# A change to a kernel

A Trainium2 kernel in raw Bass. Each change is traced through the code before it is run; then its result is given, and at the end why.

## The inputs

From the reference program:

~~~python
kernel_name = 'mk_vit_tower_cls_d1_tok_img512_r4_8c1fb7'
~~~

The reference program's inputs, by name, type and shape:

~~~text
x: float32 [32, 1, 128, 128]
cls_tok: float32 [1, 1, 128]
L0_tok_W1_w: float32 [128, 256]
L0_tok_W1_b: float32 [128]
L0_tok_W1_sw: float32 [128, 256]
L0_tok_W1_sb: float32 [128]
L0_tok_W2_w: float32 [128, 256]
L0_tok_W2_b: float32 [128]
L0_tok_W2_sw: float32 [128, 256]
L0_tok_W2_sb: float32 [128]
L0_tok_W3_w: float32 [128, 128]
L0_tok_W3_b: float32 [128]
L0_tok_eps_in1: float32 [256]
L0_tok_eps_out1: float32 [128]
L0_tok_eps_in2: float32 [256]
L0_tok_eps_out2: float32 [128]
L0_attn_Wq: float32 [128, 128]
L0_attn_bq: float32 [128]
L0_attn_Wk: float32 [128, 128]
L0_attn_bk: float32 [128]
L0_attn_Wv: float32 [128, 128]
L0_attn_bv: float32 [128]
L0_attn_Wo: float32 [128, 128]
L0_attn_bo: float32 [128]
L0_attn_rel_k: float32 [137, 16]
L0_attn_rel_v: float32 [137, 16]
L0_ffn_Wr: float32 [8, 128]
L0_ffn_br: float32 [8]
L0_ffn_W1: float32 [8, 128, 256]
L0_ffn_b1: float32 [8, 256]
L0_ffn_W2: float32 [8, 256, 128]
L0_ffn_b2: float32 [8, 128]
~~~

## The kernel

This version passes the check below. Parts that the changes do not touch are left out, as marked.

~~~python
from contextlib import ExitStack
import numpy as np
import concourse.bass as bass
from concourse import mybir
ALU = mybir.AluOpType
ACT = mybir.ActivationFunctionType
AX_X = mybir.AxisListType.X
F32 = mybir.dt.float32
F32R = mybir.dt.float32r
P = 128
IMG = 32
NPATCH = 64
PAIRS = IMG // 2
TOK = IMG * NPATCH
C = 128
PIX = 256
H, HD = 8, 16
PJ = H // 2
QC = NPATCH + 1
E = 8
FH = 256
BLK = 512
NBLK = TOK // BLK
TPB = BLK // P
MAX_REL = 68
SCALE = 1.0 / float(np.sqrt(C))
EPS = 1e-5
ALL = TOK + IMG
NT = PAIRS + 1
FB = ALL // 5
K_ID, K_PE, K_E8, K_VM, K_E8T = 0, 128, 256, 384, 512
K_PM, K_HP, K_KP, K_PR, K_PRIO = 640, 644, 646, 648, 664
K_ALL = 672
V_B1, V_SB1, V_EO1, V_B2, V_SB2, V_EO2, V_BQ, V_BK, V_BV, V_FB1 = 0, 1, 2, 3, 4, 5, 6, 7, 8, 9
NVEC = V_FB1 + E * FH // P
# ... lines 36 to 42 stand in the diff
    c = np.arange(P)[None, :]
    k = np.zeros((P, K_ALL), np.float32)
    k[:, K_ID:K_ID + P] = p == c
    pos = np.arange(NPATCH, dtype=np.float32)[:, None]
    div = np.exp(np.arange(0, C, 2, dtype=np.float32) * np.float32(-np.log(10000.0) / C))
    ang = pos * div
    pe = np.stack([np.sin(ang), np.cos(ang)], axis=-1).reshape(NPATCH, C)
    k[:, K_PE:K_PE + C] = np.concatenate([pe, pe], axis=0)
    k[:, K_E8:K_E8 + P] = p // HD == c % H
    k[:, K_VM:K_VM + P] = p % 2 == (c // HD) % 2
    k[:, K_E8T:K_E8T + P] = p % H == c // HD
    k[:, K_PM:K_PM + PJ] = p // 32 == np.arange(PJ)
    k[:, K_HP:K_HP + 2] = (p // HD) % 2 == np.arange(2)
    k[:, K_KP:K_KP + 2] = p % 2 == np.arange(2)
    k[:, K_PR:K_PR + PAIRS] = p // H == np.arange(PAIRS)
    k[:, K_PRIO:K_PRIO + E] = E - np.arange(E)[None, :]
    return k
def vit_kernel(nc, consts, x, cls_tok, W1_w, W1_b, W1_sw, W1_sb, W2_w, W2_b, W2_sw, W2_sb, W3_w, W3_b,
               eps_in1, eps_out1, eps_in2, eps_out2, Wq, bq, Wk, bk, Wv, bv, Wo, bo, rel_k, rel_v,
               Wr, br, fW1, fb1, fW2, fb2, out):
    with ExitStack() as ctx:
# ... lines 64 to 67 left out
        bank = [ctx.enter_context(nc.psum_tensor(f"bank{i}", [P, 512], F32)) for i in range(8)]
        kc = sb("kc", K_ALL)
        ident = kc[:, K_ID:K_ID + P]
        region_c = sb("region_c", PJ * IMG * QC)
        PT = region_c[:, :].rearrange("p (j b q) -> p j b q", j=PJ, b=IMG)
# ... lines 73 to 76 left out
        QP = region_d[:, 0:PJ * TOK].rearrange("p (j b q) -> p j b q", j=PJ, b=IMG)
        QPf = region_d[:, 0:PJ * TOK].rearrange("p (j t) -> p j t", j=PJ)
        HB = region_d[:, :].rearrange("p (u s t) -> p u s t", u=2, s=2)
        pc_rep = region_d[:, 0:TOK].rearrange("p (r h d) -> p r h d", r=PAIRS, h=H)
# ... lines 81 to 85 left out
        rvd = region_d[:, 3072:3072 + QC * HD].rearrange("p (q d) -> p q d", q=QC)
# ... lines 87 to 96 left out
        OT = xnT
        OTc = sb("OTc", IMG)
        vbd = sb("vbd", IMG * C)
        VBD = vbd[:, :].rearrange("p (b c) -> p b c", b=IMG)
        RVBD = sb("RVBD", QC * 32)
        RV = RVBD[:, :].rearrange("p (q s d) -> p q s d", q=QC, s=2)
# ... lines 103 to 135 left out
        clsv = sb("clsv", 8)
        kcq = sb("kcq", NPATCH)
        vcq = sb("vcq", NPATCH)
        Sc = sb("Sc", PAIRS * H)
        Sct = sb("Sct", PAIRS * H)
        cx = sb("cx", 2 * QC)
        p0d = sb("p0d", 4 * NPATCH)
        sml = sb("sml", 16)
        p0x = sb("p0x", IMG)
        ptt = sb("ptt", NPATCH)
# ... lines 146 to 149 left out
        nSc = sb("nSc", PAIRS * H)
        PcA = sb("PcA", PAIRS * H)
# ... lines 152 to 160 left out
        A2 = region_a[:, :].rearrange("p (j b q) -> p j b q", j=PJ, b=IMG)
# ... lines 162 to 170 left out
        names = """d_const d_rows d_bias d_w1 d_w2 d_x0 d_x1 d_x2 d_small d_rel d_rvd d_attn d_ffn d_fw1 d_out w1hi_ok w1_split xlo_ok xhi_ok
        vec_ps vecs_ok eo_act ei_act feo_ok wn_ok wnT_ps wnT_okA wnT_ok cls_n misc_ps misc_ok nb_ok
        d_cls d_w3 xperm_ok xT_ps xT_evA xT_evD g_ps gate_ok tmin_ok tanh_ok m_ok in_ps xi_ok y_ps h0_ok ve_ok rstd_ok
        xn_ok xnT_ps xnT_ok xnTd_ok q_ps k_ps v_ps QT_ok KT_ok QP_ok KM_ok VBD_ok cls_ps clsv_ok
        a2_ps a2_evA a2_evD kcq_ok tc_ok ua_ok uc_ok tcT_ps tc_red c0_ps cx_ok cexp_ok p0d_ok p0T_ps ptc_ok
        pc_m ve_c rstd_c
        s1_ps st_ok s_ps top_ok e_ok r_ok pn_ok pc_ok pt_ps pt_ok w1_ps w1_ev
# ... lines 178 to 181 left out
        S = {n: sem(n) for n in names}
# ... lines 183 to 193 left out
        def _(sp_):
# ... lines 195 to 204 left out
            for i, w in enumerate((Wq, Wk, Wv, Wo)):
                sp_.dma_start(wqkvo[:, i * C:(i + 1) * C], w).then_inc(S["d_attn"], 16)
            for par in range(2):
                src = bass.AP(tensor=rel_v.tensor, offset=rel_v.offset + 5 * HD, ap=[[HD, NPATCH], [1, QC * HD]])
                sp_.dma_start(region_d[par:P:2, 3072:3072 + QC * HD], src).then_inc(S["d_rvd"], 16)
            sp_.wait_ge(S["st_ok"], PAIRS)
# ... lines 211 to 214 left out
            for g in range(5):
                sp_.wait_ge(S["acc_ok"], 5 + 5 * (E - 1) + g + 1)
                if g < 4:
                    for b2 in range(2):
                        sp_.dma_start(ov[b2, 1:QC, 4 * g:4 * g + 4, :],
                                      acc[64 * b2:64 * b2 + 64, 4 * g:4 * g + 4, :]).then_inc(S["d_out"], 16)
                else:
                    sp_.dma_start(out[:, 0, :], acc[0:IMG, PAIRS, :]).then_inc(S["d_out"], 16)
            sp_.wait_ge(S["d_out"], 16 * 9)
        @block.gpsimd
        def _(pool):
# ... lines 226 to 247 left out
            bb = [P, BLK // NPATCH, NPATCH]
# ... lines 249 to 252 left out
            def deviation(n):
                pool.wait_ge(S["ve_ok"], n + 1)
                g.tensor_tensor(rstd[:, n * TPB:(n + 1) * TPB], ve[:, n * TPB:(n + 1) * TPB], mhalf[:, :],
                                ALU.pow).then_inc(S["rstd_ok"], 1)
            def queries(n):
                b = slice(n * BLK, (n + 1) * BLK)
                pool.wait_ge(S["QT_ok"], n + 1)
                g.tensor_tensor(QPf[:, 0, b], QT[:, b], kc[:, K_PM:K_PM + 1].to_broadcast([P, BLK]), ALU.mult)\
                    .then_inc(S["QP0_ok"], 1)
                if n == 0:
                    pool.wait_ge(S["kcq_ok"], 1)
                g.tensor_tensor(tc_[:, b].rearrange("p (b q) -> p b q", q=NPATCH),
                                QT[:, b].rearrange("p (b q) -> p b q", q=NPATCH),
# ... lines 266 to 273 stand in the diff
            deviation(3)
            for n in range(NBLK):
                queries(n)
            for n in range(NBLK):
                b = slice(n * BLK, (n + 1) * BLK)
                pool.wait_ge(S["KM_ok"], n + 1)
                kt = KT[:, b].rearrange("p (b q) -> p b q", q=NPATCH)
                g.tensor_tensor(kt, kt, relkT[:, 65:129].unsqueeze(1).to_broadcast(bb), ALU.add)\
                    .then_inc(S["ua_ok"], 1)
            pool.wait_ge(S["d_small"], 64)
            for n in range(NBLK):
                hv = h0[:, n * BLK:(n + 1) * BLK].rearrange("p (t c) -> p t c", c=C)
                ins = g.tensor_tensor(hv, hv, bob[:, :].unsqueeze(1).to_broadcast([P, TPB, C]), ALU.add)
            ins.then_inc(S["h0o_ok"], 1)
            for p in range(PAIRS):
                pool.wait_ge(S["r_ok"], p + 1)
                e_, r_ = SP[p % 4], rsum[:, 8 * (p % 2):8 * (p % 2) + 8]
                ev = e_[:, 0:512].rearrange("p (j k s) -> p j k s", j=PJ, s=2)
                rv = r_.rearrange("p (j s) -> p j s", j=PJ).unsqueeze(2).to_broadcast([P, PJ, NPATCH, 2])
# ... lines 293 to 296 left out
            def low(n):
                b = slice(n * BLK, n * BLK + (BLK if n < NBLK else IMG))
# ... lines 299 to 301 left out
            for n in range(5):
                m = P if n < NBLK else IMG
                w = TPB if n < NBLK else 1
# ... lines 305 to 312 left out
        def _(act):
            a = nc.scalar
            link = chain(act, "act_c")
            a.dma_start(kc[:, :], consts).then_inc(S["d_const"], 16)
# ... lines 317 to 319 left out
            def evac_xT(t):
# ... lines 321 to 323 left out
                a.activation(dst, bank[t % 2][:, :].rearrange("p (j m) -> p m j", j=4), ACT.Copy)\
                    .then_inc(S["xT_evA"], 1)
            def softplus(n):
# ... lines 327 to 330 left out
                a.activation(gate[:, b], bank[4 + n % 2][:, :], ACT.Identity, bias=nb[:, 0:1])\
                    .then_inc(S["gate_ok"], 1)
# ... lines 333 to 350 left out
            a.activation(wnT[:, 0:256], bank[3][:, 0:256], ACT.Copy).then_inc(S["wnT_okA"], 1)
# ... lines 352 to 359 left out
            a.activation(misc[:, :], bank[2][:, 128:128 + M_ALL], ACT.Copy).then_inc(S["misc_ok"], 1)
# ... lines 361 to 366 left out
            def evac_xn(n):
                b = slice(n * BLK, (n + 1) * BLK)
                act.wait_ge(S["xnT_ps"], n + 1)
                a.activation(xnT[:, b], bank[2 + n % 2][:, :], ACT.Copy).then_inc(S["xnT_ok"], 1)
                a.activation(xnTd[:, b, :], bank[2 + n % 2][:, :].unsqueeze(2).to_broadcast([P, BLK, 2]),
                             ACT.Copy).then_inc(S["xnTd_ok"], 1)
            def evac_qk(n):
                b = slice(n * BLK, (n + 1) * BLK)
                act.wait_ge(S["q_ps"], n + 1)
                a.activation(QT[:, b], bank[6][:, :], ACT.Identity, bias=vecs[:, V_BQ:V_BQ + 1])\
                    .then_inc(S["QT_ok"], 1)
# ... lines 378 to 383 stand in the diff
                    for s in range(2):
                        last = a.activation(
                            VBD[:, 4 * u:4 * u + 4, :].rearrange("p b (j s d) -> p (b j) s d", s=2, d=HD)[:, :, s],
# ... lines 387 to 400 stand in the diff
                a.activation(A2[:, :, :, 8 * i:8 * i + 4].rearrange("p j b q -> p (j b) q"),
                             bank[(2 * i) % 4][:, :].rearrange("p (q m) -> p m q", q=4), ACT.Copy)\
                    .then_inc(S["a2_evA"], 1)
                if i % 2 == 1:
                    n = i // 2
# ... lines 406 to 413 stand in the diff
                    p = i - 1
                    act.wait_ge(S["top_ok"], p + 1)
                    if p >= 4:
                        act.wait_ge(S["pt_ps"], p - 3)
                        act.wait_ge(S["pc_ok"], p - 3)
                    if p >= 2:
                        act.wait_ge(S["r_ok"], p - 1)
                    o = 8 * (p % 2)
                    a.activation(SP[p % 4][:, 512:520], SP[p % 4][:, 512:520], ACT.Exp)
                    src = bank[2 + p % 2][:, :].rearrange("p (j k s) -> p j s k", j=PJ, s=2)
                    dst = SP[p % 4][:, 0:512].rearrange("p (j k s) -> p j s k", j=PJ, s=2)
                    for h in range(H):
# ... lines 426 to 439 stand in the diff
                act.wait_ge(S["x2T_ps"], n + 1)
                a.activation(x_hi[:, n * BLK:n * BLK + m], bank[7][:, 0:m], ACT.Copy).then_inc(S["xhi_ok"], 1)
                a.activation(xn2T[:, n * BLK:n * BLK + m], bank[7][:, 0:m], ACT.Copy).then_inc(S["x2T_ok"], 1)
            def gelu(i):
                e, s, blk = i // 10, i % 2, (i // 2) % 5
                act.wait_ge(S["h_ps"], i + 1)
                if e >= 2 and i % 10 == 0:
                    act.wait_ge(S["y2_ps"], 5 * (e - 1))
                v = V_FB1 + 2 * e + s
                a.activation(HB[:, e % 2, s, blk * FB:(blk + 1) * FB], bank[i % 4][:, 0:FB], ACT.Gelu,
                             bias=vecs[:, v:v + 1]).then_inc(S["gelu_ok"], 1)
# ... lines 451 to 460 left out
            for n in range(5):
                m = BLK if n < NBLK else IMG
                act.wait_ge(S["cT_ps"], n + 1)
                a.activation(combT[0:E, n * BLK:n * BLK + m], bank[4 + n % 4][0:E, 0:m], ACT.Copy)\
# ... lines 465 to 468 left out
        def _(dve):
# ... lines 470 to 489 left out
            def clamp(n):
                b = slice(n * BLK, (n + 1) * BLK)
                dve.wait_ge(S["g_ps"], n + 1)
                v.tensor_scalar(sp[:, b], bank[4 + n % 2][:, :], nb[:, 0:1], 30.0, ALU.add, ALU.min).then_inc(S["tmin_ok"], 1)
# ... lines 494 to 521 left out
            dve.wait_ge(S["rstd_c"], 1)
            link(v.tensor_copy(sml[0:1, 0:1], clsn[0:1, 2:3]))
            v.tensor_scalar(clsn[0:1, :], clsr[0:1, :], mv[0:1, 0:1], sml[0:1, 0:1], ALU.subtract, ALU.mult)\
                .then_inc(S["cls_n"], 1)
            clamp(0)
            evac_xT(5)
            clamp(1)
            evac_xT(7)
            dve.wait_ge(S["d_rvd"], 32)
            for s in range(2):
                v.tensor_scalar(RV[:, :, s, :], rvd, kc[:, K_KP + s:K_KP + s + 1], None, ALU.mult)
                if s == 0:
# ... lines 534 to 540 stand in the diff
                dve.wait_ge(S["m_ok"], n + 1)
                v.scalar_tensor_tensor(xi[:, b], bank[IN_BANKS[n]][:, :], nb[:, 1:2], gate[:, b], op0=ALU.add,
                                       op1=ALU.mult).then_inc(S["xi_ok"], 1)
            def embed(n):
                b = slice(n * BLK, (n + 1) * BLK)
                dve.wait_ge(S["y_ps"], n + 1)
                v.tensor_tensor(h0[:, b].rearrange("p (t c) -> p t c", c=C),
                                bank[Y_BANKS[n]][:, :].rearrange("p (t c) -> p t c", c=C),
                                posb[:, :].unsqueeze(1).to_broadcast([P, TPB, C]), ALU.add)\
                    .then_inc(S["h0_ok"], 1)
                dve.wait_ge(S["h0_ok"], n + 1)
                moments(h0, n, TPB, P, "ve_ok")
# ... lines 553 to 571 left out
            def masked_queries(n):
                b = slice(n * BLK, (n + 1) * BLK)
                dve.wait_ge(S["QT_ok"], n + 1)
                for j in range(1, PJ):
                    last = v.tensor_scalar(QPf[:, j, b], QT[:, b], kc[:, K_PM + j:K_PM + j + 1], None, ALU.mult)
                last.then_inc(S["QP_ok"], 1)
            def masked_keys(n):
                b = slice(n * BLK, (n + 1) * BLK)
                dve.wait_ge(S["KT_ok"], n + 1)
                for s in range(2):
                    last = v.tensor_scalar(KM[:, b, s], KT[:, b], kc[:, K_HP + s:K_HP + s + 1], None, ALU.mult)
                last.then_inc(S["KM_ok"], 1)
# ... lines 584 to 591 stand in the diff
                    .then_inc(S["relkb_ok"], 1)
            dve.wait_ge(S["cls_ps"], 1)
            link(v.tensor_tensor(clsv[:, 0:2], bank[2][:, CLS:CLS + 2], vecs[:, V_BQ:V_BK + 1], ALU.add))
            link(v.tensor_copy(clsv[:, 2:3], bank[2][:, CLS + 2:CLS + 3]))
            link(v.tensor_tensor(clsv[:, 3:4], clsv[:, 1:2], relkT[:, 64:65], ALU.add))
            link(v.tensor_tensor(clsv[:, 4:5], clsv[:, 3:4], clsv[:, 0:1], ALU.mult))
            v.tensor_tensor(clsv[:, 5:6], clsv[:, 2:3], relvT[:, 64:65], ALU.add).then_inc(S["clsv_ok"], 1)
# ... lines 599 to 615 stand in the diff
                dve.wait_ge(S["tcT_ps"], g + 1)
                dst = (Sc if g < 4 else Sct)[:, (g % 4) * 32:(g % 4) * 32 + 32]
                v.tensor_reduce(dst, bank[4 + g % 4][:, :].rearrange("p (m d) -> p m d", d=HD), axis=AX_X,
                                op=ALU.add).then_inc(S["tc_red"], 1)
            for i in range(8):
                if i < 4:
                    masked_keys(i)
                dve.wait_ge(S["a2_ps"], 2 * i + 2)
                v.tensor_copy(A2[:, :, :, 8 * i + 4:8 * i + 8].rearrange("p j b q -> p (j b) q"),
                              bank[(2 * i + 1) % 4][:, :].rearrange("p (q m) -> p m q", q=4))\
# ... lines 626 to 633 stand in the diff
                if p >= 2:
                    dve.wait_ge(S["s_ps"], p - 1)
                v.tensor_tensor(ST[p % 2].rearrange("p (j m) -> p j m", j=PJ),
                                bank[p % 2][:, :].rearrange("p (j m) -> p j m", j=PJ),
                                A2[:, :, 2 * p:2 * p + 2, :].rearrange("p j b q -> p j (b q)"), ALU.add)\
                    .then_inc(S["st_ok"], 1)
            def softmax(p, r, new):
                if r is not None:
                    q = slice(8 * (r % 2), 8 * (r % 2) + 8)
                    dve.wait_ge(S["e_ok"], r + 1)
                    total = mark(v.tensor_tensor(esum[:, q], esum[:, q], SP[r % 4][:, 512:520], ALU.add))
                if p is not None:
                    o = slice(8 * (p % 2), 8 * (p % 2) + 8)
                    dve.wait_ge(S["s_ps"], p + 1)
                    most = mark(v.tensor_reduce(top[:, o].rearrange("p (j s) -> p j s", j=PJ),
                                                bank[2 + p % 2][:, :].rearrange("p (j k s) -> p j s k", j=PJ, s=2),
# ... lines 650 to 662 left out
                    add(new)
                if p is not None:
                    after(most)
                    if p >= 4:
                        dve.wait_ge(S["pc_ok"], p - 3)
                    v.tensor_tensor(SP[p % 4][:, 512:520], ntop[:, o], nSc[:, p * H:(p + 1) * H], ALU.subtract)\
                        .then_inc(S["top_ok"], 1)
            def probs(p):
                dve.wait_ge(S["pt_ps"], p + 1)
                v.tensor_copy(PT[:, :, 2 * p:2 * p + 2, 0:NPATCH],
                              bank[4 + p % 2][:, :].rearrange("p (j b q) -> p j b q", j=PJ, b=2)).then_inc(S["pt_ok"], 1)
            cv = cx[:, :].rearrange("p (b k) -> p b k", b=2)
# ... lines 675 to 682 stand in the diff
                v.tensor_scalar(cv[:, :, NPATCH], m2, -1.0, c00, ALU.mult, ALU.add).then_inc(S["cx_ok"], 1)
            def class_probs():
                dve.wait_ge(S["cexp_ok"], 1)
                link(v.tensor_reduce(r2, cv, axis=AX_X, op=ALU.add))
                link(v.reciprocal(sml[:, 8:10], r2))
                v.tensor_tensor(p0d[:, :].rearrange("p (b k s) -> p b k s", b=2, s=2),
                                cv[:, :, 0:NPATCH].unsqueeze(3).to_broadcast([P, 2, NPATCH, 2]),
                                sml[:, 8:10].unsqueeze(2).unsqueeze(3).to_broadcast([P, 2, NPATCH, 2]), ALU.mult)
                link(v.tensor_tensor(sml[:, 10:12], cv[:, :, NPATCH], sml[:, 8:10], ALU.mult))
                v.tensor_tensor(p0x[:, :].rearrange("p (r b) -> p r b", b=2),
                                kc[:, K_PR:K_PR + PAIRS].unsqueeze(2).to_broadcast([P, PAIRS, 2]),
                                sml[:, 10:12].unsqueeze(1).to_broadcast([P, PAIRS, 2]), ALU.mult)\
                    .then_inc(S["p0d_ok"], 1)
# ... lines 696 to 702 stand in the diff
                                                  pv[:, :, :, 0], kc[:, K_KP:K_KP + 1], tv, op0=ALU.mult,
                                                  op1=ALU.add)
                    if b2 == 0:
# ... lines 706 to 722 stand in the diff
                                     PcA[:, 32 * n:32 * n + 32].unsqueeze(2).to_broadcast([P, 32, HD]))
                last.then_inc(S["rep_ok"], 1)
            dve.wait_ge(S["w1_ev"], 8)
            for n in range(NBLK):
                b = slice(n * BLK, (n + 1) * BLK)
                dve.wait_ge(S["pcT_ps"], n + 1)
                if n:
                    dve.wait_ge(S["pc_m"], n)
                v.tensor_tensor(tmpx[:, :].rearrange("p (b q) -> p b q", q=NPATCH),
                                bank[5 + n % 3][:, :].rearrange("p (b q) -> p b q", q=NPATCH),
                                vcq[:, :].unsqueeze(1).to_broadcast([P, 8, NPATCH]), ALU.mult)\
                    .then_inc(S["pcx_ok"], 1)
                dve.wait_ge(S["pcx_ok"], n + 1)
                v.tensor_tensor(OT[:, b], OT[:, b], tmpx[:, :], ALU.add).then_inc(S["pc_m"], 1)
            dve.wait_ge(S["d_fw1"], 16)
            v.tensor_copy(w1_hi[:, :], w1_sb[:, :]).then_inc(S["w1hi_ok"], 1)
            dve.wait_ge(S["pc_m"], NBLK)
            ov = OT[:, :].rearrange("p (b q) -> p b q", q=NPATCH)
# ... lines 741 to 746 left out
            link(v.scalar_tensor_tensor(OTc[:, :], bank[4][:, 0:IMG], vecs[:, V_BV:V_BV + 1], OTc[:, :],
                                        op0=ALU.add, op1=ALU.add))
            v.scalar_tensor_tensor(OTc[:, :], bank[4][:, IMG:2 * IMG], clsv[:, 5:6], OTc[:, :], op0=ALU.mult,
# ... lines 750 to 752 left out
            link(v.memset(lg[:, PAIRS * E:NT * E], 0.0))
            def residual(n):
                if n < NBLK:
# ... lines 756 to 763 left out
            def norm2(n):
                full = n < NBLK
# ... lines 766 to 779 left out
            prio = kc[:, K_PRIO:K_PRIO + E].unsqueeze(1).to_broadcast(full)
# ... lines 781 to 784 left out
            v.tensor_tensor(lv[:, 0:PAIRS, :], lp[:, 0:PAIRS, :],
                            brb[:, :].unsqueeze(1).to_broadcast([P, PAIRS, E]), ALU.add)
            link(v.tensor_tensor(lv[0:IMG, PAIRS, :], lp[0:IMG, PAIRS, :], brb[0:IMG, :], ALU.add))
# ... lines 788 to 806 left out
            for g in range(5):
                dve.wait_ge(S["base_ps"], g + 1)
                if g < NBLK:
# ... lines 810 to 815 left out
            for e in range(E):
                for g in range(5):
# ... lines 818 to 820 left out
                    for i in range(4 if g < 4 else 1):
                        t = 4 * g + i
                        m = P if t < PAIRS else IMG
# ... lines 824 to 828 left out
        def _(pe):
            t_ = nc.tensor
            def mm(o, l, r, start=True, stop=True):
                return t_.matmul(o, l, r, start=start, stop=stop)
            def patches(t):
# ... lines 834 to 837 left out
                for j in range(4):
                    src = (2 * s + r) * 1024 + (4 * jh + j) * P
                    last = t_.transpose(bank[t % 2][:, j * P:(j + 1) * P], xperm[:, src:src + P], ident)
                last.then_inc(S["xT_ps"], 1)
            def embed1(w, n):
                b = slice(n * BLK, (n + 1) * BLK)
                if n >= 2 and w == 0:
                    pe.wait_ge(S["gate_ok"], n - 1)
                    pe.wait_ge(S["tmin_ok"], n - 1)
                if w == 0 and n % 2 == 0:
                    pe.wait_ge(S["xT_evA"], n + 2)
                    pe.wait_ge(S["xT_evD"], n + 2)
                o = bank[4 + n % 2] if w == 0 else bank[IN_BANKS[n]]
                mm(o[:, :], WnT[:, w, 0, :], xT[:, 0, b], True, False)
                mm(o[:, :], WnT[:, w, 1, :], xT[:, 1, b], False, True)\
                    .then_inc(S["g_ps" if w == 0 else "in_ps"], 1)
            def keep_warm(times):
                for _ in range(times):
                    mm(bank[7][:, 0:P], ident, ident)
# ... lines 857 to 862 left out
            t_.transpose(bank[2][:, 0:NVEC], rows[0:NVEC, :], ident[0:NVEC, 0:NVEC]).then_inc(S["vec_ps"], 1)
# ... lines 864 to 866 left out
            for w in range(2):
# ... lines 868 to 870 left out
                for r in range(2):
                    last = t_.transpose(bank[3][:, (2 * w + r) * P:(2 * w + r + 1) * P],
                                        wn[:, w, r * P:(r + 1) * P], ident)
                last.then_inc(S["wnT_ps"], 1)
            keep_warm(1)
            embed1(0, 0)
            patches(4)
            patches(5)
            embed1(0, 1)
            patches(6)
            patches(7)
            pe.wait_ge(S["d_w3"], 16)
            pe.wait_ge(S["d_rel"], 64)
            pe.wait_ge(S["cls_n"], 1)
            o = bank[2][:, 128:128 + M_ALL]
            t_.transpose(o[:, M_W3:M_W3 + C], w3[:, :], ident)
            t_.transpose(o[:, M_WR:M_WR + E], wr[0:E, :], ident[0:E, 0:E])
            t_.transpose(o[:, M_RK:M_RK + P], rel_rows[:, 0:C], ident)
            t_.transpose(o[:, M_RK + P:M_RK + P + 1], rel_rows[0:1, C:2 * C], ident[0:1, 0:1])
            t_.transpose(o[:, M_RV:M_RV + 65], rel_rows[0:65, 2 * C:3 * C], ident[0:65, 0:65])
            t_.transpose(o[:, M_XC:M_XC + 1], clsn[0:1, :], ident[0:1, 0:1]).then_inc(S["misc_ps"], 1)
# ... lines 892 to 906 stand in the diff
                last.then_inc(S["y_ps"], 1)
            def turn1(n):
                pe.wait_ge(S["xn_ok"], n + 1)
                if n == 0:
                    pe.wait_ge(S["clsv_ok"], 1)
                if n == 1:
                    pe.wait_ge(S["h0_ok"], 1)
                if n >= 2:
                    pe.wait_ge(S["xnTd_ok"], n - 1)
# ... lines 916 to 935 stand in the diff
                    for i in range(4):
                        im = 8 * n + 4 * half + i
# ... lines 938 to 960 stand in the diff
                pe.wait_ge(S["tc_ok" if g < 4 else "uc_ok"], n + 1)
                if g >= 4:
                    pe.wait_ge(S["tc_red"], g - 3)
                for i in range(TPB):
                    t = n * TPB + i
                    last = t_.transpose(bank[4 + n][:, i * P:(i + 1) * P], src[:, t * P:(t + 1) * P], ident)
                last.then_inc(S["tcT_ps"], 1)
            pe.wait_ge(S["QP_ok"], 4)
            pe.wait_ge(S["QP0_ok"], 4)
            pe.wait_ge(S["VBD_ok"], 8)
            pe.wait_ge(S["relkb_ok"], 2)
            for a in range(16):
                if a >= 4:
                    pe.wait_ge(S["a2_evA" if a % 2 == 0 else "a2_evD"], (a - 4) // 2 + 1)
                elif a >= 2:
                    pe.wait_ge(S["xnTd_ok"], 4)
                for i in range(4):
                    q = 4 * a + i
                    last = mm(bank[a % 4][:, i * P:(i + 1) * P], relk_bd[:, 2 * (64 - q):2 * (64 - q) + P],
                              QP[:, :, :, q])
                last.then_inc(S["a2_ps"], 1)
                if a == 7:
                    pe.wait_ge(S["h0_ok"], 4)
# ... lines 984 to 991 stand in the diff
                    pe.wait_ge(S["a2_evD"], 8)
                    pe.wait_ge(S["KM_ok"], 4)
                else:
                    pe.wait_ge(S["st_ok"], p - 1)
                o = bank[p % 2][:, :].rearrange("p (j b q) -> p j b q", j=PJ, b=2)
                for b2 in range(2):
                    im = 2 * p + b2
                    last = mm(o[:, :, b2, :], KM[:, im * NPATCH:(im + 1) * NPATCH, :].rearrange("p t s -> p (t s)"),
                              QP[:, :, im, :])
                last.then_inc(S["s1_ps"], 1)
            def turn_scores(p):
                pe.wait_ge(S["st_ok"], p + 1)
                if p >= 2:
                    pe.wait_ge(S["top_ok"], p - 1)
                    pe.wait_ge(S["e_ok"], p - 1)
                for j in range(PJ):
                    last = t_.transpose(bank[2 + p % 2][:, j * P:(j + 1) * P], ST[p % 2][:, j * P:(j + 1) * P], ident)
                last.then_inc(S["s_ps"], 1)
            def turn_probs(p):
# ... lines 1011 to 1020 stand in the diff
            def values(p):
                u = p // 2
                pe.wait_ge(S["pt_ok"], p + 1)
                if p == 0:
                    pe.wait_ge(S["ptc_ok"], 1)
                if u >= 2:
                    pe.wait_ge(S["w1_ev"], u - 1)
                for b2 in range(2):
                    im = 2 * p + b2
                    c0 = (im % 4) * QC
                    for j in range(PJ):
                        last = mm(bank[6 + u % 2][32 * j:32 * j + 32, c0:c0 + QC], VBD[:, im, 32 * j:32 * j + 32],
                                  PT[:, j, im, :])
# ... lines 1034 to 1056 stand in the diff
                    pe.wait_ge(S["pt_ok"], PAIRS)
                if n in (1, 2):
                    pe.wait_ge(S["w1_ev"], 8)
                if n == 3:
                    pe.wait_ge(S["pcx_ok"], 1)
                for i in range(TPB):
                    last = t_.transpose(bank[5 + n % 3][:, i * P:(i + 1) * P],
                                        pc_rep[:, n * TPB + i, :, :].rearrange("p h d -> p (h d)"), ident)
                last.then_inc(S["pcT_ps"], 1)
            for n in range(4):
                if n == 2:
                    pe.wait_ge(S["e_ok"], PAIRS)
                for i in range(16):
                    q = 16 * n + i
                    for j in range(PJ):
                        last = mm(bank[n][32 * j:32 * j + 32, i * IMG:(i + 1) * IMG],
# ... lines 1073 to 1076 left out
            mm(bank[4][:, IMG:2 * IMG], kc[:, K_E8T:K_E8T + P], p0x[:, :])
            for j in range(PJ):
                last = mm(bank[4][32 * j:32 * j + 32, 0:IMG], RVBD[:, 32 * NPATCH:32 * NPATCH + 32], PT[:, j, :, NPATCH])
# ... lines 1080 to 1082 left out
            for n in range(NBLK):
                if n >= 2:
                    pe.wait_ge(S["h1_ok"], n - 1)
                for i in range(TPB):
                    t = n * TPB + i
                    last = mm(bank[5 + n % 2][:, i * C:(i + 1) * C], OT[:, t * P:(t + 1) * P], wo)
                last.then_inc(S["op_ps"], 1)
                if n == 1:
                    mm(bank[4][0:IMG, 128:256], OTc[:, :], wo).then_inc(S["opc_ps"], 1)
            def turn2(n):
# ... lines 1093 to 1095 left out
                for i in range(TPB if n < 4 else 1):
                    m = P if n < 4 else IMG
                    last = t_.transpose(bank[7][:, i * P:i * P + m], ST[n % 2][0:m, i * C:(i + 1) * C], ident[0:m, 0:m])
                last.then_inc(S["x2T_ps"], 1)
            def up(e, blk):
                for s in range(2):
# ... lines 1102 to 1107 left out
                    mm(o, w1_hi[:, w], x_hi[:, t], True, False)
                    mm(o, w1_lo[:, w], x_hi[:, t], False, False)
                    mm(o, w1_hi[:, w], x_lo[:, t], False, True).then_inc(S["h_ps"], 1)
            def router(n):
# ... lines 1112 to 1114 left out
                for t in range(4 * n, 4 * n + TPB if n < NBLK else NT):
                    m = P if t < PAIRS else IMG
                    last = mm(bank[4][0:m, 256 + t * E:256 + (t + 1) * E], xn2T[:, t * P:t * P + m], WrT)
# ... lines 1118 to 1132 left out
            def down(e):
                for g in range(5):
# ... lines 1135 to 1138 left out
                    for i in range(4 if g < 4 else 1):
                        t = 4 * g + i
                        m = P if t < PAIRS else IMG
                        for s in range(2):
                            last = mm(bank[4 + (10 + u) % 4][0:m, i * C:(i + 1) * C], HB[:, e % 2, s, t * P:t * P + m],
# ... lines 1144 to 1149 left out
            for g in range(5):
                if g == 4:
                    pe.wait_ge(S["cT_ok"], 1)
                for i in range(4 if g < 4 else 1):
                    t = 4 * g + i
                    m = P if t < PAIRS else IMG
                    last = t_.transpose(bank[4 + g % 4][0:E, i * P:i * P + m], comb[0:m, t * E:(t + 1) * E],
                                        ident[0:m, 0:m])
                last.then_inc(S["cT_ps"], 1)
            pe.wait_ge(S["d_small"], 64)
            for g in range(5):
# ... lines 1161 to 1165 left out
                for i in range(4 if g < 4 else 1):
                    t = 4 * g + i
                    m = P if t < PAIRS else IMG
                    last = mm(bank[4 + u % 4][0:m, i * C:(i + 1) * C], combT[0:E, t * P:t * P + m], b2s[0:E, :])
# ... lines 1170 to 1175 left out
_NAMES = ['x', 'cls_tok'] + ['L0_tok_' + n for n in (
    'W1_w', 'W1_b', 'W1_sw', 'W1_sb', 'W2_w', 'W2_b', 'W2_sw', 'W2_sb', 'W3_w', 'W3_b', 'eps_in1', 'eps_out1',
    'eps_in2', 'eps_out2')] + ['L0_attn_' + n for n in (
        'Wq', 'bq', 'Wk', 'bk', 'Wv', 'bv', 'Wo', 'bo', 'rel_k', 'rel_v')] + ['L0_ffn_' + n for n in (
            'Wr', 'br', 'W1', 'b1', 'W2', 'b2')]
def kernel(**inputs):
# ... lines 1182 to 1191 left out
    args.append(nc.dram_tensor("out_0", (IMG, QC, C), _mybir.dt.float32, kind="ExternalOutput").ap())
# ... lines 1193 to 1195 left out
~~~

## The check

Each version is built for the chip and then run in the instruction-level simulator with its race detector on. The run must end, and the outputs must be finite and agree with the reference within bounds. A version can fail by a data race, a semaphore race, a deadlock, NaN or inf, wrong values, a read of memory that it has not written, or a refusal by the build. The simulator fills memory that was never written with NaN and refuses most reads of bytes that still belong to an earlier tile.

## Change 1, to the kernel above

~~~diff
--- before.py
+++ after.py
@@ -36,7 +36,7 @@
 M_W3, M_WR, M_RK, M_RV, M_XC = 0, 128, 136, 265, 330
 M_ALL = 331
 IN_BANKS = (6, 7, 0, 1)
-Y_BANKS = (3, 6, 4, 5)
+Y_BANKS = (3, 5, 4, 5)
 CLS = 128 + M_ALL
 def constants():
     p = np.arange(P)[:, None]
@@ -266,8 +266,8 @@
                                 kcq[:, :].unsqueeze(1).to_broadcast(bb), ALU.mult).then_inc(S["tc_ok"], 1)
             gated(0)
             gated(1)
+            deviation(0)
             gated(2)
-            deviation(0)
             gated(3)
             deviation(1)
             deviation(2)
@@ -378,6 +378,7 @@
                 act.wait_ge(S["k_ps"], n + 1)
                 a.activation(KT[:, b], bank[7][:, :], ACT.Identity, bias=vecs[:, V_BK:V_BK + 1])\
                     .then_inc(S["KT_ok"], 1)
+            def evac_v(n):
                 for half in range(2):
                     u = 2 * n + half
                     act.wait_ge(S["v_ps"], u + 1)
@@ -387,14 +388,12 @@
                             bank[half][:, :].rearrange("p (m s d) -> p m s d", s=2, d=HD)[:, :, s],
                             ACT.Copy, scale=kc[:, K_KP + s:K_KP + s + 1])
                     last.then_inc(S["VBD_ok"], 1)
-            evac_xn(0)
-            evac_xn(1)
-            evac_qk(0)
-            evac_xn(2)
-            evac_qk(1)
-            evac_xn(3)
-            evac_qk(2)
-            evac_qk(3)
+            for n in range(NBLK):
+                evac_xn(n)
+                if n:
+                    evac_v(n - 1)
+                evac_qk(n)
+            evac_v(3)
             act.wait_ge(S["clsv_ok"], 1)
             for i in range(8):
                 act.wait_ge(S["a2_ps"], 2 * i + 1)
@@ -406,8 +405,8 @@
                     b = slice(n * BLK, (n + 1) * BLK)
                     act.wait_ge(S["ua_ok"], n + 1)
                     a.activation(KT[:, b], KT[:, b], ACT.Copy, scale=clsv[:, 0:1]).then_inc(S["uc_ok"], 1)
-            for i in range(PAIRS + 5):
-                if i == 1:
+            for i in range(1, PAIRS + 1):
+                if i == 4:
                     act.wait_ge(S["cx_ok"], 1)
                     a.activation(cx[:, :], cx[:, :], ACT.Exp, scale=SCALE).then_inc(S["cexp_ok"], 1)
                 if 1 <= i <= PAIRS:
@@ -426,14 +425,6 @@
                         last = a.activation(dst[:, h // 2, h % 2], src[:, h // 2, h % 2], ACT.Exp, scale=SCALE,
                                             bias=ntop[:, o + h:o + h + 1], accum_out=esum[:, o + h:o + h + 1])
                     last.then_inc(S["e_ok"], 1)
-                p = i - 5
-                if 0 <= p < PAIRS and p % 2 == 1:
-                    u = p // 2
-                    act.wait_ge(S["w1_ps"], u + 1)
-                    o = bank[6 + u % 2][:, 0:4 * QC].rearrange("p (b q) -> p b q", b=4)
-                    a.activation(OT[:, 256 * u:256 * u + 256].rearrange("p (b q) -> p b q", b=4),
-                                 o[:, :, 0:NPATCH], ACT.Copy)
-                    a.activation(OTc[:, 4 * u:4 * u + 4], o[:, :, NPATCH], ACT.Copy).then_inc(S["w1_ev"], 1)
             a.preload_act_table_set("gelu_and_others")
             def evac_x2(n):
                 m = BLK if n < NBLK else IMG
@@ -534,7 +525,6 @@
                     clamp(2)
             dve.wait_ge(S["d_small"], 64)
             link(v.tensor_tensor(posb[:, :], posb[:, :], kc[:, K_PE:K_PE + C], ALU.add))
-            clamp(3)
             def inner(n):
                 b = slice(n * BLK, (n + 1) * BLK)
                 dve.wait_ge(S["in_ps"], n + 1)
@@ -584,8 +574,7 @@
             def norm1(n):
                 normalise(h0, n, TPB, P, "rstd_ok", "xn_ok", "xnT_ps", n - 1)
             inner(0)
-            inner(1)
-            embed(0)
+            clamp(3)
             dve.wait_ge(S["misc_ok"], 1)
             for s in range(2):
                 v.tensor_scalar(RKB[:, :, s], relkT, kc[:, K_HP + s:K_HP + s + 1], None, ALU.mult)\
@@ -599,17 +588,19 @@
             v.tensor_scalar(kcq[:, :], misc[:, M_RK + 63:M_RK - 1:-1], clsv[:, 1:2], None, ALU.add)\
                 .then_inc(S["kcq_ok"], 1)
             v.tensor_scalar(vcq[:, :], misc[:, M_RV + 63:M_RV - 1:-1], clsv[:, 2:3], None, ALU.add)
-            embed(1)
+            embed(0)
+            inner(1)
             norm1(0)
             inner(2)
+            embed(1)
             inner(3)
             norm1(1)
             embed(2)
+            masked_queries(0)
             norm1(2)
-            masked_queries(0)
             embed(3)
+            masked_queries(1)
             norm1(3)
-            masked_queries(1)
             masked_queries(2)
             masked_queries(3)
             def red(g):
@@ -626,8 +617,6 @@
                     .then_inc(S["a2_evD"], 1)
                 if i >= 4:
                     red(i - 4)
-            for g in range(4, 8):
-                red(g)
             link(v.tensor_scalar(nSc[:, :], Sc[:, :], -SCALE, None, ALU.mult))
             def add(p):
                 dve.wait_ge(S["s1_ps"], p + 1)
@@ -675,8 +664,8 @@
             m2, c00, r2 = sml[:, 2:4], sml[:, 4:5], sml[:, 6:8]
             def class_scores():
                 dve.wait_ge(S["c0_ps"], 1)
-                cps = bank[4][:, 0:P].rearrange("p (b k) -> p b k", b=2)
-                v.tensor_copy(c00, bank[4][:, P:P + 1])
+                cps = bank[7][:, 0:P].rearrange("p (b k) -> p b k", b=2)
+                v.tensor_copy(c00, bank[7][:, P:P + 1])
                 link(v.tensor_reduce(m2, cps, axis=AX_X, op=ALU.max))
                 link(v.tensor_scalar(m2, m2, c00, None, ALU.max))
                 v.tensor_tensor(cv[:, :, 0:NPATCH], cps, m2.unsqueeze(2).to_broadcast([P, 2, NPATCH]), ALU.subtract)
@@ -696,7 +685,7 @@
             def class_turned():
                 dve.wait_ge(S["p0T_ps"], 1)
                 for b2 in range(2):
-                    pv = bank[5][:, b2 * P:(b2 + 1) * P].rearrange("p (r j s) -> p r j s", r=PAIRS, j=PJ)
+                    pv = bank[6][:, b2 * P:(b2 + 1) * P].rearrange("p (r j s) -> p r j s", r=PAIRS, j=PJ)
                     tv = ptt[:, :].rearrange("p (r j) -> p r j", j=PJ)
                     link(v.tensor_scalar(tv, pv[:, :, :, 1], kc[:, K_KP + 1:K_KP + 2], None, ALU.mult))
                     last = v.scalar_tensor_tensor(PT[:, :, b2:IMG:2, NPATCH].rearrange("p j r -> p r j"),
@@ -706,17 +695,27 @@
                         link(last)
                 last.then_inc(S["ptc_ok"], 1)
             add(0)
-            for p in range(PAIRS + 3):
+            def outputs(u):
+                dve.wait_ge(S["w1_ps"], u + 1)
+                o = bank[6 + u % 2][:, 0:4 * QC].rearrange("p (b q) -> p b q", b=4)
+                v.tensor_copy(OT[:, 256 * u:256 * u + 256].rearrange("p (b q) -> p b q", b=4), o[:, :, 0:NPATCH])
+                v.tensor_copy(OTc[:, 4 * u:4 * u + 4], o[:, :, NPATCH]).then_inc(S["w1_ev"], 1)
+            for p in range(PAIRS + 6):
                 softmax(p if p < PAIRS else None, p - 2 if 0 <= p - 2 < PAIRS else None,
                         p + 1 if p + 1 < PAIRS else None)
-                if p == 0:
+                if 3 <= p < PAIRS + 3:
+                    probs(p - 3)
+                if p < 2:
+                    red(4 + 2 * p)
+                    red(5 + 2 * p)
+                if p == 2:
                     class_scores()
-                if p == 1:
+                if p == 3:
                     class_probs()
-                if p == 2:
+                if p == 4:
                     class_turned()
-                if p >= 3:
-                    probs(p - 3)
+                if p >= 6 and p % 2 == 1:
+                    outputs((p - 7) // 2)
             dve.wait_ge(S["pc_ok"], PAIRS)
             for n in range(NBLK):
                 last = v.tensor_copy(pc_rep[:, 4 * n:4 * n + 4, :, :].rearrange("p r h d -> p (r h) d"),
@@ -892,15 +891,13 @@
             embed1(0, 2)
             pe.wait_ge(S["wnT_ok"], 1)
             embed1(1, 0)
-            embed1(1, 1)
             embed1(0, 3)
-            embed1(1, 2)
             def embed3(n):
                 pe.wait_ge(S["xi_ok"], n + 1)
-                if n == 0:
-                    pe.wait_ge(S["misc_ok"], 1)
-                if n >= 2:
-                    pe.wait_ge(S["gate_ok"], n + 1)
+                if n:
+                    pe.wait_ge(S["gate_ok"], (4, 3, 4)[n - 1])
+                if n == 3:
+                    pe.wait_ge(S["h0_ok"], 2)
                 for i in range(TPB):
                     t = n * TPB + i
                     last = mm(bank[Y_BANKS[n]][:, i * C:(i + 1) * C], xi[:, t * P:(t + 1) * P], W3T)
@@ -916,20 +913,19 @@
                 for i in range(TPB):
                     last = t_.transpose(bank[2 + n % 2][:, i * P:(i + 1) * P], ST[n % 2][:, i * C:(i + 1) * C], ident)
                 last.then_inc(S["xnT_ps"], 1)
-            def qkv(n):
+            def queries_keys(n):
                 b = slice(n * BLK, (n + 1) * BLK)
                 pe.wait_ge(S["xnT_ok"], n + 1)
-                if n == 0:
-                    pe.wait_ge(S["d_attn"], 64)
-                    pe.wait_ge(S["xi_ok"], 4)
-                    pe.wait_ge(S["h0_ok"], 2)
-                else:
+                if n:
                     pe.wait_ge(S["QT_ok"], n)
                 mm(bank[6][:, :], wq, xnT[:, b]).then_inc(S["q_ps"], 1)
                 if n:
                     pe.wait_ge(S["KT_ok"], n)
                 mm(bank[7][:, :], wk, xnT[:, b]).then_inc(S["k_ps"], 1)
+            def values_of(n):
                 pe.wait_ge(S["xnTd_ok"], n + 1)
+                if n == 0:
+                    pe.wait_ge(S["xi_ok"], 4)
                 for half in range(2):
                     if n:
                         pe.wait_ge(S["VBD_ok"], 2 * n - 1 + half)
@@ -938,23 +934,30 @@
                         last = mm(bank[half][:, i * C:(i + 1) * C],
                                   xnTd[:, im * NPATCH:(im + 1) * NPATCH, :].rearrange("p t s -> p (t s)"), wv)
                     last.then_inc(S["v_ps"], 1)
-            embed3(0)
+            pe.wait_ge(S["misc_ok"], 1)
             pe.wait_ge(S["d_attn"], 64)
             mm(bank[2][:, CLS:CLS + 1], wq, xcT)
             mm(bank[2][:, CLS + 1:CLS + 2], wk, xcT)
             mm(bank[2][:, CLS + 2:CLS + 3], wv, xcT).then_inc(S["cls_ps"], 1)
-            embed1(1, 3)
+            embed3(0)
+            embed1(1, 1)
+            embed1(1, 2)
             embed3(1)
             turn1(0)
+            embed1(1, 3)
             embed3(2)
+            queries_keys(0)
             turn1(1)
-            qkv(0)
+            values_of(0)
             embed3(3)
+            queries_keys(1)
             turn1(2)
-            qkv(1)
+            values_of(1)
+            queries_keys(2)
             turn1(3)
-            qkv(2)
-            qkv(3)
+            values_of(2)
+            queries_keys(3)
+            values_of(3)
             def turn_cls(g):
                 n = g % 4
                 src = tc_ if g < 4 else KT
@@ -984,8 +987,6 @@
                     pe.wait_ge(S["KT_ok"], 4)
                 if a >= 8 and a % 2 == 1:
                     turn_cls((a - 8) // 2)
-            for g in range(4, 8):
-                turn_cls(g)
             def scores(p):
                 if p < 2:
                     pe.wait_ge(S["a2_evA"], 8)
@@ -1011,10 +1012,8 @@
                 pe.wait_ge(S["pn_ok"], p + 1)
                 if p >= 2:
                     pe.wait_ge(S["pt_ok"], p - 1)
-                elif p == 0:
-                    pe.wait_ge(S["cx_ok"], 1)
                 else:
-                    pe.wait_ge(S["ptc_ok"], 1)
+                    pe.wait_ge(S["tc_red"], 5 + p)
                 for j in range(PJ):
                     last = t_.transpose(bank[4 + p % 2][:, j * P:(j + 1) * P], SP[p % 4][:, j * P:(j + 1) * P], ident)
                 last.then_inc(S["pt_ps"], 1)
@@ -1034,23 +1033,27 @@
                 if p % 2 == 1:
                     last.then_inc(S["w1_ps"], 1)
             scores(0)
-            pe.wait_ge(S["tc_red"], 8)
-            t_.transpose(bank[4][:, 0:P], Sct[:, :], ident)
-            mm(bank[4][:, P:P + 1], kc[:, K_E8:K_E8 + P], clsv[:, 4:5]).then_inc(S["c0_ps"], 1)
-            for p in range(PAIRS + 4):
+            for p in range(PAIRS + 5):
                 if p < PAIRS:
                     turn_scores(p)
                 if p + 1 < PAIRS:
                     scores(p + 1)
+                if p < 2:
+                    turn_cls(4 + 2 * p)
+                    turn_cls(5 + 2 * p)
                 if p == 2:
+                    pe.wait_ge(S["tc_red"], 8)
+                    t_.transpose(bank[7][:, 0:P], Sct[:, :], ident)
+                    mm(bank[7][:, P:P + 1], kc[:, K_E8:K_E8 + P], clsv[:, 4:5]).then_inc(S["c0_ps"], 1)
+                if p == 4:
                     pe.wait_ge(S["p0d_ok"], 1)
                     for b2 in range(2):
-                        last = t_.transpose(bank[5][:, b2 * P:(b2 + 1) * P], p0d[:, b2 * P:(b2 + 1) * P], ident)
+                        last = t_.transpose(bank[6][:, b2 * P:(b2 + 1) * P], p0d[:, b2 * P:(b2 + 1) * P], ident)
                     last.then_inc(S["p0T_ps"], 1)
                 if 0 <= p - 3 < PAIRS:
                     turn_probs(p - 3)
-                if p >= 4:
-                    values(p - 4)
+                if p >= 5:
+                    values(p - 5)
             def turn_pc(n):
                 pe.wait_ge(S["rep_ok"], n + 1)
                 if n == 0:
~~~

### Trace

1. Hunks, in order.
 - Y_BANKS[1] moves from bank 6 to bank 5.
 - Pool: `deviation(0)` moves ahead of `gated(2)`.
 - ACT: the VBD evacuation is split into `evac_v` and the evacuations are interleaved; semaphores xnT_ok, xnTd_ok, QT_ok, KT_ok, VBD_ok.
 - ACT pair loop: `cx` exp moves to i == 4; the `w1_ps`/`w1_ev` evacuation leaves ACT.
 - DVE: `clamp(3)`, `inner`, `embed`, `norm1` and `masked_queries` are reordered.
 - DVE: the loop `for g in range(4, 8): red(g)` before `nSc` is removed; those reds go into pairs 0 and 1.
 - DVE: class scores read bank 7, turned class probabilities bank 6; new `outputs(u)` reads banks 6/7 and writes OT, OTc.
 - PE: `embed1`, `embed3` and q/k/v are reordered with new waits; `turn_cls(4..7)`, class scores and `values` are shifted.

2. Bank 5 for `embed3(1)`. Could it overwrite gate data of block 3? `embed1(0, 3)` wrote bank 5; its readers are ACT (gate_ok 4) and `clamp(3)`. The wait is `(4, 3, 4)[0]` = gate_ok 4. `xi_ok` 2 comes from `inner(1)`, behind `clamp(3)` on DVE, whose queue is strict FIFO. `embed3(2)` on bank 4 waits gate_ok 3. `embed3(3)` reuses bank 5 and waits `h0_ok` 2, the increment of `embed(1)`, which reads bank 5. Bank reuse holds.

3. Pool and DVE order: does `deviation(0)` block `gated(2)` in a cycle? It needs ve_ok 1 from `embed(0)`, which needs y_ps 1 from `embed3(0)`, which needs xi_ok 1 from `inner(0)`, which needs m_ok 1 from `gated(0)`. `inner(1)` needs `gated(1)`, still earlier. `inner(2)` needs m_ok 3 after `deviation(0)`, which is already fed. No cycle among the printed waits. The bodies of `gated` and the ACT order of `softplus` are left out, so whether m_ok 1 could need `clamp(3)` is not shown.

4. PE against ACT in projection. PE: qk0, turn1(1), v0, embed3(3), qk1, turn1(2), v1, qk2, turn1(3), v2, qk3, v3. ACT: xn0, qk0, xn1, v0, qk1, xn2, v1, qk2, xn3, v2, qk3, v3. Each ACT item has its producer earlier in the PE list. `turn1(2)` needs xn_ok 3; DVE reaches `norm1(2)` after `masked_queries(0)`, which needs only QT_ok 1. `turn1(3)` needs `norm1(3)`, behind `masked_queries(1)` and QT_ok 2 from qk1. It progresses.

5. Bank reuse in projection. Bank 6 was read by `inner(0)` and bank 7 by `inner(1)`; `queries_keys(0)` follows `embed3(2)`, which waited xi_ok 3. Banks 0 and 1 were read by `inner(2)` and `inner(3)`; `values_of(0)` waits xi_ok 4. Half 0 of block 1 waits VBD_ok 1, half 1 VBD_ok 2. These hold. The later reads of xT by `embed1(1, 3)` depend on left-out region layouts; no finding.

6. The removed reds before `nSc`. After the change the tail of the A2 loop reads, for i = 7, `red(i - 4)`, that is `red(3)`, and then at once `link(v.tensor_scalar(nSc[:, :], Sc[:, :], -SCALE, None, ALU.mult))`. `red(3)` writes `Sc[:, 96:128]` with `.then_inc(S["tc_red"], 1)`. The next DVE instruction reads all of Sc. Is there a wait between?
 - `link(...)` receives an instruction that has already been issued when its argument is evaluated, so any wait it adds falls after `nSc`, not before it.
 - `red` waits only `tcT_ps` before its own reduce. No `dve.wait_ge(S["tc_red"], 4)` stands there.

7. How was this ordered before? `red(7)` waited tcT_ps 8. `turn_cls(7)` issues that increment only after `pe.wait_ge(S["tc_red"], g - 3)` = tc_red 4, so DVE had an ordering through PE on the completion of `red(3)`. The removal takes that path away. For the other columns, a2_ps 16 at i = 7 depends on a2_evD 6, the copy of i = 5, which follows `red(0)` only; `red(1)` and `red(2)` have no semaphore path to `nSc` either.

8. Does DVE order alone close it? The Trainium skill's Vector-engine page says the pipeline DRAIN does not make a same-engine read-after-write safe, and reports stale reads where a reduce result is consumed by the next op with no semaphore. The kernel itself puts waits at such places: `dve.wait_ge(S["h0_ok"], n + 1)` after `embed`'s own write, and `dve.wait_ge(S["pcx_ok"], n + 1)` before reading tmpx. The read of `Sc[:, 96:128]` directly after the write is therefore unordered, on every schedule. The same page says one intervening Vector op removed the stale read, but between `red(3)` and `nSc` there is none.

9. Remaining pair loop. Pair 0: PE issues `turn_cls(4)` and `(5)` after `scores(1)`; DVE runs `softmax(0, None, 1)`, then red 4 and 5. Pair 1 does 6 and 7. At p = 2 PE waits tc_red 8 before writing bank 7, so `red(7)`'s read of that bank has finished. `turn_probs(0)` waits tc_red 5 for bank 4, `turn_probs(1)` tc_red 6 for bank 5.

10. Class chain: `class_scores` at DVE p = 2 gives cx_ok; ACT takes it at i = 4 before pair 3; `class_probs` at p = 3 gives p0d_ok; PE at p = 4 turns into bank 6; `class_turned` at p = 4 gives ptc_ok; `values(0)` at PE p = 5 waits for it. No cycle.

11. `outputs(u)`: u = 0 at DVE p = 7 needs w1_ps 1, from `values(1)` at PE p = 6. `values(4)` at PE p = 9 needs w1_ev 1. The last, u = 7, is at p = 21, inside `range(PAIRS + 6)`, after `values(15)` at PE p = 20. Its readers on DVE follow `dve.wait_ge(S["w1_ev"], 8)`, so the move to DVE is ordered for OT and OTc.

12. Weighing. Banks, semaphore counts and loop ends hold in the printed code. The one fault is the unguarded read of Sc by `nSc` right after `red(3)`, which no printed wait closes and which occurs in every run. The forecast is a data race reported by the detector on Sc, before the outputs are compared.

Verdict before the run: it fails with a data race (chance of passing: 8 in 100).

### Result

The version failed with a data race.

~~~text
RaceCondition: Single-core race (core 0)
READ(Sc) without proper synchronization with prior op WRITE(Sc) which is DVE instruction #128, but this READ is only synchronized with DVE instructions through #127.
Prior Instruction I-970 : DVE TensorReduce wait:S[tcT_ps]>=2 out=[dt.float32@Sc_set+32:[[128, 128], [1, 32]]] in=[dt.float32@bank5_set:[[512, 128], [16, 32], [1, 16]]] op=AluOpType.add axis=AxisListType.X  update:S[tc_red]++1
Current Instruction I-979 : DVE TensorScalarPtr out=[dt.float32@nSc_set:[[128, 128], [1, 128]]] in=[dt.float32@Sc_set:[[128, 128], [1, 128]], -0.08838834764831843] op0=AluOpType.mult reverse0=False op1=AluOpType.bypass reverse1=False apply_transpose=False is_tensor_scalar_addr=False is_scalar_tensor_tensor=False is_tensor_tensor_scan=False negate_second_output=False  update:S[dve_c]++1
~~~

## Trying a fix

Steps 6 and 7 found this fault. The prior write, I-970, is `red(1)` into `Sc` at +32, DVE #128; I-979 is `nSc`, ordered only through #127. A repair can make DVE wait for `tc_red` 4 just before `nSc`, which covers `red(0)` to `red(3)`.

~~~diff
--- before.py
+++ after.py
@@ -618,4 +618,5 @@
                 if i >= 4:
                     red(i - 4)
+            dve.wait_ge(S["tc_red"], 4)
             link(v.tensor_scalar(nSc[:, :], Sc[:, :], -SCALE, None, ALU.mult))
             def add(p):
~~~

Exactly four increments of `tc_red` precede the wait on DVE, and `red(4)` comes after it, so the count is exact and reachable. PE feeds all four through `turn_cls(0)` to `turn_cls(3)`, without needing `nSc`, so no cycle arises. `Sct` is already guarded by `tc_red` 8. The remaining risk is a hidden second fault: `queries_keys(0)` no longer waits for `xi_ok` 4, and region layouts are left out. That weighs moderately. Chance of passing: 80 in 100.

The patched version passed the check.

The run confirms that the added wait for `tc_red` 4 removes the reported race and that no second fault shows in this check; the patched version was not run on a chip. It cures the fault at its reader, covers `red(0)` to `red(3)`, and takes back nothing of the change. It holds `nSc` for nothing beyond the four reduces whose results `nSc` reads. The forecast's doubt about `queries_keys(0)` was a guess at left-out layouts.

## Why change 1 failed

The rule that decides is that on the Vector engine a read after a same-engine write needs a covering wait or an explicit drain; the Vector-engine page of the Trainium skill, cited in step 8, says that the pipeline DRAIN does not make such a read safe. In the passing kernel the path through `turn_cls(7)` and `red(7)` supplied that order. After the change the a = 15 group still carries `a2_evD` 6, the copy of i = 5, and nothing later.

On a chip the reported pair has Vector instructions in between, and the Trainium skill says one such instruction removed the measured staleness. `red(3)` directly precedes the read, but its 32 columns come last in `Sc`; whether they would be read stale is not run and not settled.

The trace in hindsight. Steps 6 to 8 decided it, and step 7's count of what `a2_ps` 16 still covers holds.

Step 12 is too narrow in "right after `red(3)`": three reduces, `red(1)` to `red(3)`, are uncovered, and the message names `red(1)`.

Step 6 rested on the body of `link`, which is left out; the `dve_c` increment in the message, with no wait printed there, fits it. Step 3 left `gated` and `softplus` open. The patched version passes with the same order, which settles the open points of steps 3 and 5 for the simulator only.

To carry over. When a consumer block is moved away from between producers and a later reader on the same Vector queue, check whether its waits were what ordered the reader behind the producers, and trace which completed instruction the remaining waits still cover.
